# A change to a kernel

A Trainium2 kernel in raw Bass. Each change is traced through the code before it is run; then its result is given, and at the end why.

## The inputs

From the reference program:

~~~python
kernel_name = 'mk_conv_seq_d1_conv_nchw256_r4_8aa79f'
~~~

The reference program's inputs, by name, type and shape:

~~~text
x: float32 [16, 64, 16, 16]
L0_conv_norm1_g: float32 [64]
L0_conv_norm1_b: float32 [64]
L0_conv_in_w: float32 [192, 64]
L0_conv_in_b: float32 [192]
L0_conv_out_w: float32 [64, 64]
L0_conv_out_b: float32 [64]
L0_conv_proj_w: float32 [64, 64]
L0_conv_proj_b: float32 [64]
L0_conv_norm2_g: float32 [64]
L0_conv_norm2_b: float32 [64]
L0_conv_fc1_w: float32 [256, 64]
L0_conv_fc1_b: float32 [256]
L0_conv_fc2_w: float32 [64, 256]
L0_conv_fc2_b: float32 [64]
~~~

## The kernel

This version passes the check below. Parts that the changes do not touch are left out, as marked.

~~~python
from contextlib import ExitStack
import numpy as np
import concourse.bass as bass
from concourse import mybir
F32 = mybir.dt.float32
F32R = mybir.dt.float32r
ALU = mybir.AluOpType
ACT = mybir.ActivationFunctionType
AX = mybir.AxisListType
B, C, HH, WW = 16, 64, 16, 16
WIN, SHIFT = 8, 4
HEADS = 8
D = C // HEADS
HIDDEN = 4 * C
EPS = 1e-6
P = 128
TOK = HH * WW
TILES = B // 2
L = WIN * WIN
BLK = TOK // P
GRP = BLK * 2
SLOTS = 4
RG = SLOTS * D
M2 = HIDDEN // P
STEP = 2 * TOK
STEPS = TILES // 2
ALL = TILES * TOK
QB = 4
VB = 5
# ... lines 30 to 36 stand in the diff
E_SLOT = E_ONES + 2
E_ROW = E_SLOT + SLOTS
E_G1 = E_ROW + 2
# ... lines 40 to 46 stand in the diff
            return ctx.enter_context(nc.sbuf_tensor(name, shape, dtype))
        def bank(name, n=1):
            return ctx.enter_context(nc.psum_tensor(name, [P, n, 512], F32))
        def sem(name):
            return ctx.enter_context(nc.semaphore(name))
# ... lines 52 to 59 stand in the diff
        ones2 = early[:, E_ONES:E_ONES + 2]
        slot_mask = early[:, E_SLOT:E_SLOT + SLOTS]
        row_mask = early[:, E_ROW:E_ROW + 2]
        g1 = early[:, E_G1:E_G1 + 1]
        g2 = early[:, E_G1 + 1:E_G1 + 2]
        w_in_t = early[:, E_IN:EARLY]
        w_fc1_t = late[:, 0:HIDDEN]
        w_fc2_t = late[:, HIDDEN:HIDDEN + M2 * C]
        w_v_x = late[0:C, HIDDEN + M2 * C:HIDDEN + M2 * C + P]
        out_w_x = late[0:C, HIDDEN + M2 * C + P:HIDDEN + M2 * C + 2 * P]
        proj_w_t = late[0:C, HIDDEN + M2 * C + 2 * P:LATE]
        mean_w = sb("mean_w", [C, P])
        w_scaled = sb("w_scaled", [P, 3 * C])
        w_qkv = sb("w_qkv", [P, 3 * C])
        b_qk = sb("b_qk", [P, 1])
        b_v = sb("b_v", [P, 1])
        w_out = sb("w_out", [P, 2, C])
# ... lines 77 to 80 left out
        minus_sel = sb("minus_sel", [P, 4, 2, L], F32R)
        zeros = sb("zeros", [P, P])
# ... lines 83 to 87 left out
        xhat = sb("xhat", [P, 2, TOK])
        xn = sb("xn", [P, 2, TOK])
        qk = sb("qk", [P, QB, 2, TOK])
        masked = sb("masked", [P, QB, SLOTS, 2, TOK])
        vz = sb("vz", [P, VB, 2, BLK, HEADS, 4 * D])
# ... lines 93 to 99 left out
        attn = sb("attn", [P, TOK])
        y_all = sb("y_all", [P, ALL])
        y_sq = sb("y_sq", [P, TOK])
        y_msq = sb("y_msq", [P, BLK, 2])
        y_var = sb("y_var", [P, BLK, 2])
        rstd2 = sb("rstd2", [P, BLK, 2])
        z_all = sb("z_all", [P, ALL])
        hidden = sb("hidden", [P, 2, M2, 2, STEP])
        result = sb("result", [P, 2, STEP])
# ... lines 109 to 118 stand in the diff
        half_set = sem("half_set")
# ... lines 120 to 125 stand in the diff
        w_in_scaled = sem("w_in_scaled")
        w_in_mean_done = sem("w_in_mean_done")
        w_qkv_made = sem("w_qkv_made")
# ... lines 129 to 133 left out
        w_fc1_made = sem("w_fc1_made")
        x_stats_done = sem("x_stats_done")
        x_moments_done = sem("x_moments_done")
        x_var_done = sem("x_var_done")
        x_rstd_done = sem("x_rstd_done")
# ... lines 139 to 148 stand in the diff
        max_found = sem("max_found")
        max_transposed = sem("max_transposed")
# ... lines 151 to 165 left out
        y_rstd_spread = sem("y_rstd_spread")
        z_done = sem("z_done")
        fc1_done = sem("fc1_done")
# ... lines 169 to 175 left out
            return next(i for i, (a, b) in enumerate(XTOK) if a <= k < b)
        def tile_ok(k):
# ... lines 178 to 183 stand in the diff
        @block.sync
        def _(sp):
            def mask_heads(k, dst, src, done):
                b = k % QB
                sp.wait_ge(qk_copied, k + 1)
                if k < QB:
                    sp.wait_ge(masked_zeroed[k], 1)
                else:
                    sp.wait_ge(scores_shifted, 2 * (k - QB) + 2)
                for h in range(SLOTS):
                    sp.dma_start(masked[dst + h:dst + C:SLOTS, b, h], qk[src + h:src + C:SLOTS, b]).then_inc(done, 16)
            for i, (a, b) in enumerate(XTOK[:2]):
                sp.dma_start(x_tok[:, a * TOK:b * TOK], x_tok_d[:, a * TOK:b * TOK]).then_inc(xtok_loaded[i], 16)
            mask_heads(0, C, 0, q_masked[0])
            for k in range(1, TILES):
                mask_heads(k, 0, C, k_masked[k % QB])
                mask_heads(k, C, 0, q_masked[k % QB])
            for s in range(STEPS):
                sp.wait_ge(result_done, s + 1)
                sp.dma_start(out_d[:, s * STEP:(s + 1) * STEP], result[:, s % 2]).then_inc(stored[s], 16)
# ... lines 204 to 206 left out
        def _(pe):
            def warm_up(products):
                for _ in range(products):
# ... lines 210 to 239 stand in the diff
                t = slice((2 * n + u) * L, (2 * n + u + 1) * L)
                return nc.tensor.matmul(ps[L * u:L * u + L, g, n * TOK:(n + 1) * TOK], qk[r:r + RG, b, w, t],
# ... lines 242 to 256 stand in the diff
                scores_ready(k, w)
# ... lines 258 to 268 stand in the diff
                            ins = score_unit(ps_s, 0, qk, k, w, n, g, u)
                    if n == BLK - 1:
# ... lines 271 to 277 stand in the diff
                    for g in range(2):
                        for u in range(2):
                            score_unit(ps_t, C, qk, j, w, n, g, u)
            def shift_scores(k, w):
                if w == 0:
                    pe.wait_ge(max_spread, k + 1)
                if k + w == 0:
                    pe.wait_ge(minus_sel_made, 1)
                for g in range(2):
                    ins = nc.tensor.matmul(ps_t[:, g, :], minus_sel[:, 2 * w + g].rearrange("q u j -> q (u j)"),
                                           max_x[:, k % 2, :], start=False, stop=True, skip_group_check=True)
                ins.then_inc(scores_shifted, 1)
            def weigh_values(k, w):
                pe.wait_ge(probs_done, 2 * k + w + 1)
                if w == 0:
                    pe.wait_ge(v_copied, 2 * k + 2)
                    if k >= 1:
# ... lines 295 to 301 stand in the diff
                            c = ((g * BLK + n) * SLOTS + h) * L
                            ins = nc.tensor.matmul(u5[32 * h:32 * h + 32, w, n, :, g, :],
                                                   vz[:, k % VB, w, n, SLOTS * g + h, :], probs[:, w, c:c + L],
                                                   start=True, stop=True, tile_position=(0, 32 * h))
                ins.then_inc(values_weighed, 1)
            def project_out(k):
# ... lines 308 to 320 stand in the diff
                pe.wait_ge(y_squared, k + 1)
                for n in range(BLK):
                    for s in range(2):
                        for j in range(4):
                            c = n * P + 32 * j
                            src = y_sq[:, c:c + 32] if s else y_all[:, k * TOK + c:k * TOK + c + 32]
                            ins = nc.tensor.matmul(ps_o[32 * j:32 * j + 32, 0, 4 * n + 2 * s:4 * n + 2 * s + 2], src, ones2,
                                                   start=True, stop=True, tile_position=(0, 32 * j))
                ins.then_inc(y_summed, 1)
            def y_spread(k):
                pe.wait_ge(y_rstd_done, k + 1)
                if k < TILES - 2:
                    pe.wait_ge(v_copied, 2 * min(k + AHEAD + 3, TILES))
                elif k == TILES - 2:
                    pe.wait_ge(sums_transposed, TILES)
# ... lines 336 to 348 stand in the diff
                    pe.wait_ge(gelu_done, 2 * (s - 1) + m + 1)
                for w in range(2):
                    r = slice(C * w, C * w + C)
                    ins = nc.tensor.matmul(ps_h[m][:, w, :], w_fc1[r, m * P:(m + 1) * P],
                                           z_all[r, s * STEP:(s + 1) * STEP],
                                           start=True, stop=True, tile_position=(C * w, 0))
                ins.then_inc(fc1_done, 1)
            def fc2(s):
                pe.wait_ge(gelu_done, 2 * s + 2)
                if s >= 2:
                    pe.wait_ge(result_done, s - 1)
                for m in range(M2):
                    for w in range(2):
                        ins = nc.tensor.matmul(ps_t[C * w:C * w + C, s % 2, :], w_fc2_t[:, m * C:(m + 1) * C],
                                               hidden[:, s % 2, m, w, :], start=(m == 0), stop=(m == M2 - 1),
                                               tile_position=(0, C * w))
# ... lines 365 to 370 stand in the diff
                                     start=True, stop=True)
                for m in range(M2):
                    nc.tensor.matmul(ps_o[:, 0, C + 1 + m:C + 2 + m], w_fc1_t[0:C, m * P:(m + 1) * P],
                                     vec[0:C, B2:B2 + 1], start=True, stop=True)
                nc.tensor.matmul(ps_o[:, 0, C + 3:C + 4], w_v_x, vec[0:C, B1:B1 + 1],
                                 start=True, stop=True).then_inc(late_products_done, 1)
            def fc1_mean():
                pe.wait_ge(w_fc1_scaled, 1)
                nc.tensor.matmul(ps_o[:, 0, TOK:2 * TOK], mean_w[:], w_fc1_s[0:C, :],
                                 start=True, stop=True).then_inc(w_fc1_mean_done, 1)
            def bias_of_v():
                pe.wait_ge(late_weights_made, 5)
                for w in range(2):
# ... lines 384 to 458 stand in the diff
            fc1(3, 1)
            fc2(3)
        @block.vector
        def _(dve):
            def groups(ap):
                return ap.rearrange("q (n c) -> q n c", n=GRP)
            def ln1_stats(k):
# ... lines 466 to 469 left out
                for n in range(GRP):
                    c = k * TOK + n * C
                    nc.vector.bn_stats(stats1[:, b, n, :], x_tok[:, c:c + C]).then_inc(x_stats_done, 1)
                dve.wait_ge(x_stats_done, GRP * k + GRP)
                for n in range(GRP):
                    ins = nc.vector.bn_aggr(mv1[:, b, n, :], stats1[:, b, n, :])
                ins.then_inc(x_moments_done, 1)
            def find_max(k, w):
                dve.wait_ge(scores_done, 2 * k + w + 1)
# ... lines 479 to 485 stand in the diff
                if k >= 1:
                    dve.wait_ge(max_spread, k)
                nc.vector.transpose(max_t[:], row_max[:]).then_inc(max_transposed, 1)
            def normalise(k):
# ... lines 490 to 492 left out
                nc.vector.transpose(sums[:].rearrange("q n r -> q (n r)"), ps_u[:, 0, :]).then_inc(sums_transposed, 1)
                dve.wait_ge(sums_transposed, k + 1)
                nc.vector.reciprocal(recip[:], sums[:, :, 2 * D:2 * D + 2]).then_inc(recip_done, 1)
# ... lines 496 to 498 left out
                nc.vector.tensor_tensor(attn_tok[:].rearrange("q n (u d) -> q n u d", u=2),
                                        sums[:, :, 0:2 * D].rearrange("q n (u d) -> q n u d", u=2),
                                        recip[:].unsqueeze(3).to_broadcast([P, 16, 2, D]),
                                        op=ALU.mult).then_inc(attn_scaled, 1)
# ... lines 503 to 505 left out
                nc.vector.transpose(attn[:], attn_tok[:].rearrange("q n e -> q (n e)")).then_inc(attn_done, 1)
            def residual(k):
# ... lines 508 to 511 left out
                nc.vector.scalar_tensor_tensor(y_all[:, tokens(k)], ps_o[:, 0, 0:TOK], b_out[:, 0:1], x_ch[:, tokens(k)],
                                               op0=ALU.add, op1=ALU.add).then_inc(y_done, 1)
            def ln2_var(k):
# ... lines 515 to 518 left out
                o = ps_o[:, 0, 0:8].rearrange("q (n s w) -> q n s w", n=BLK, s=2)
                nc.vector.scalar_tensor_tensor(y_var[:], o[:, :, 1, :], EPS, y_msq[:],
                                               op0=ALU.add, op1=ALU.subtract).then_inc(y_var_done, 1)
            def ln2_scale(k):
# ... lines 523 to 533 stand in the diff
                    nc.vector.tensor_scalar(w_out[:, u, :], ps_o[:, 0, 0:C], row_mask[:, u:u + 1], None,
                                            op0=ALU.mult).then_inc(late_weights_made, 1)
                nc.vector.tensor_tensor(b_fc1[:], ps_o[:, 0, C + 1:C + 1 + M2], vec[:, FC1B:FC1B + M2],
                                        op=ALU.add).then_inc(late_weights_made, 1)
                nc.vector.tensor_tensor(b_out[:], ps_o[:, 0, C:C + 1], vec[:, PROJB:PROJB + 1],
                                        op=ALU.add).then_inc(late_weights_made, 1)
                nc.vector.tensor_tensor(b_v[:], ps_o[:, 0, C + 3:C + 4], vec[:, BV:BV + 1],
                                        op=ALU.add).then_inc(late_weights_made, 1)
                nc.vector.tensor_scalar(w_fc1_s[:], w_fc1_t, g2, None, op0=ALU.mult).then_inc(w_fc1_scaled, 1)
            def late_bias():
                dve.wait_ge(late_weights_made, 5)
                dve.wait_ge(late_products_done, 2)
                nc.vector.tensor_tensor(b_out[:], b_out[:], ps_o[:, 0, C + 4:C + 5], op=ALU.add).then_inc(late_weights_made, 1)
                dve.wait_ge(w_fc1_mean_done, 1)
                dve.wait_ge(w_fc1_scaled, 1)
# ... lines 549 to 555 stand in the diff
            def finish(s):
                dve.wait_ge(fc2_done, s + 1)
# ... lines 558 to 560 left out
                nc.vector.scalar_tensor_tensor(result[:, s % 2, :], ps_t[:, s % 2, :], vec[:, FC2B:FC2B + 1],
                                               y_all[:, s * STEP:(s + 1) * STEP],
                                               op0=ALU.add, op1=ALU.add).then_inc(result_done, 1)
            def slot(t):
                if tile_ok(t + 1):
                    find_max(t + 1, 0)
                if tile_ok(t + AHEAD + 2):
                    ln1_stats(t + AHEAD + 2)
                if tile_ok(t - 1):
                    normalise(t - 1)
                if tile_ok(t - 2):
                    ln2_var(t - 2)
                if tile_ok(t + 1):
# ... lines 574 to 577 left out
                if tile_ok(t - 1):
                    residual(t - 1)
                if tile_ok(t - 2):
# ... lines 581 to 587 stand in the diff
                                    op0=ALU.mult, op1=ALU.mult)
            nc.vector.tensor_scalar(w_scaled[:, C:3 * C], w_in_t[:, C:3 * C], g1, None,
                                    op0=ALU.mult).then_inc(w_in_scaled, 1)
            dve.wait_ge(bias_product_done, 1)
            nc.vector.tensor_scalar(b_qk[:], ps_o[:, 0, 0:1], vec[:, BQK:BQK + 1], vec[:, QS:QS + 1],
                                    op0=ALU.add, op1=ALU.mult).then_inc(b_qk_made, 1)
            dve.wait_ge(w_in_mean_done, 1)
            dve.wait_ge(w_in_scaled, 1)
# ... lines 596 to 608 stand in the diff
                slot(t)
            ln2_var(TILES - 2)
            normalise(TILES - 1)
            ln2_scale(TILES - 2)
            residual(TILES - 1)
            ln2_var(TILES - 1)
            finish(0)
            ln2_scale(TILES - 1)
# ... lines 617 to 619 left out
        @block.scalar
        def _(act):
# ... lines 622 to 647 stand in the diff
                if k >= 1:
                    act.wait_ge(values_weighed, 2 * (k - 1) + w + 1)
                nc.scalar.activation(probs[:, w, :], ps_t[:].rearrange("q g c -> q (g c)"), ACT.Exp).then_inc(probs_done, 1)
# ... lines 651 to 653 left out
                    act.wait_ge(y_summed, k)
                nc.scalar.activation(y_sq[:], y_all[:, tokens(k)], ACT.Square).then_inc(y_squared, 1)
# ... lines 656 to 664 stand in the diff
                    act.wait_ge(y_var_done, k)
                nc.scalar.activation(y_msq[:], ps_o[:, 0, 0:8].rearrange("q (n s w) -> q n s w", n=BLK, s=2)[:, :, 0, :],
                                     ACT.Square).then_inc(y_msq_done, 1)
            def gelu(s, m):
# ... lines 669 to 673 left out
                nc.scalar.activation(hidden[:, s % 2, m], ps_h[m][:], ACT.Gelu,
                                     bias=b_fc1[:, m:m + 1]).then_inc(gelu_done, 1)
            def slot(t):
                exponentiate(t, 0)
                if tile_ok(t + AHEAD):
                    copy_qk(t + AHEAD)
                    copy_v(t + AHEAD)
                if tile_ok(t - 2):
                    square_mean(t - 2)
                exponentiate(t, 1)
                if tile_ok(t + AHEAD + 1):
                    copy_xn(t + AHEAD + 1)
# ... lines 686 to 691 stand in the diff
                    act.dma_start(late[:], late_d).then_inc(late_loaded, 16)
            act.dma_start(x_ch[:], x_ch_d).then_inc(xch_loaded, 16)
# ... lines 694 to 711 stand in the diff
            square_y(TILES - 1)
            gelu(0, 1)
            square_mean(TILES - 1)
# ... lines 715 to 718 left out
        def _(pool):
            def groups(ap):
                return ap.rearrange("q (n c) -> q n c", n=GRP)
            def ln1_rstd(k):
                b = k % 2
                pool.wait_ge(x_moments_done, k + 1)
                nc.gpsimd.tensor_scalar(var1[:, b, :], mv1[:, b, :, 1], 1.0, EPS,
                                        op0=ALU.mult, op1=ALU.add).then_inc(x_var_done, 1)
                pool.wait_ge(x_var_done, k + 1)
                nc.gpsimd.tensor_tensor(rstd1[:, b, :], var1[:, b, :], minus_half[:], op=ALU.pow).then_inc(x_rstd_done, 1)
            def ln1_scale(k):
                b = k % 2
                pool.wait_ge(x_rstd_done, k + 1)
                if k >= 2:
                    pool.wait_ge(x_transposed, k - 1)
                nc.gpsimd.tensor_tensor(groups(xhat[:, b, :]), groups(x_tok[:, tokens(k)]),
                                        rstd1[:, b, :].unsqueeze(2).to_broadcast([P, GRP, C]),
                                        op=ALU.mult).then_inc(x_scaled, 1)
            def spread_max(k):
# ... lines 738 to 740 left out
                nc.gpsimd.tensor_tensor(max_x[:, k % 2, :].rearrange("q (n i) -> q n i", n=16),
                                        max_t[:].unsqueeze(1).to_broadcast([P, 16, 32]),
                                        spread16.unsqueeze(2).to_broadcast([P, 16, 32]),
                                        op=ALU.mult).then_inc(max_spread, 1)
            def ln2_rstd(k):
# ... lines 746 to 748 left out
                nc.gpsimd.tensor_tensor(rstd2[:].rearrange("q n w -> q (n w)"), y_var[:].rearrange("q n w -> q (n w)"),
                                        minus_half[:], op=ALU.pow).then_inc(y_rstd_done, 1)
            def zero_values(b):
                nc.gpsimd.memset(vz[:, b].rearrange("q w n h e -> q (w n h e)"), 0.0).then_inc(vz_zeroed, 1)
            def slot(t):
                if tile_ok(t + AHEAD + 2):
                    ln1_rstd(t + AHEAD + 2)
                    ln1_scale(t + AHEAD + 2)
                if tile_ok(t - 2):
                    ln2_rstd(t - 2)
                if tile_ok(t + 1):
                    spread_max(t + 1)
            def zero_masked(b):
# ... lines 762 to 782 stand in the diff
            for t in range(TILES):
                slot(t)
            ln2_rstd(TILES - 2)
            ln2_rstd(TILES - 1)
def kernel(**inputs):
    import concourse.bacc as bacc
    from concourse.bass_utils import run_bass_kernel_spmd
    a = {k.replace("L0_conv_", ""): np.asarray(v) for k, v in inputs.items()}
    f = a["x"].dtype
    xr = np.roll(a["x"], (-SHIFT, -SHIFT), (2, 3)).reshape(2, TILES, C, HH // WIN, WIN, WW // WIN, WIN)
    x_ch = xr.transpose(0, 2, 1, 3, 5, 4, 6).reshape(P, ALL)
    x_tok = xr.transpose(5, 4, 6, 1, 3, 0, 2).reshape(P, ALL)
    q = np.arange(P)
    ident = np.eye(P, dtype=f)
    row_ch = (q // D // 2 % 2 * SLOTS + q // 32) * D + q % D
    qk_ch = (q % C // 32 * SLOTS + q % SLOTS) * D + q % 32 // SLOTS
    slot_mask = np.zeros((P, SLOTS), f)
    slot_mask[q, q % SLOTS] = 1
    in_w = np.concatenate([a["in_w"][qk_ch[:C]], a["in_w"][C + qk_ch[:C]], a["in_w"][2 * C:]], 0)
    sel8 = np.zeros((P, 4, 2), f)
    sel8[q, q % 32 // 8, q // L] = -1
    spread16 = np.zeros((P, 8, 2), f)
    spread16[q, q % 8, q // 32 % 2] = 1
    ones2 = np.zeros((P, 2), f)
    ones2[q, q // C] = 1.0 / C
    row_mask = np.zeros((P, 2), f)
    row_mask[q, q // D % 2] = 1
    def twice(v):
        return np.concatenate([v, v], 0)
    in_b = a["in_b"]
    q_scale = np.where(q < C, float(D) ** -0.5, 1.0).astype(f)
# ... lines 814 to 820 stand in the diff
                           twice(a["in_w"][2 * C:].T[:, row_ch]), twice(a["out_w"][:, row_ch]),
# ... lines 822 to 828 stand in the diff
    swin_block_kernel(nc, *args)
    r = run_bass_kernel_spmd(nc, [arrays], core_ids=[0])
    out = np.asarray(r.results[0]["out_d"]).reshape(2, C, TILES, HH // WIN, WW // WIN, WIN, WIN)
    out = out.transpose(0, 2, 1, 3, 5, 4, 6).reshape(B, C, HH, WW)
    return np.roll(out, (SHIFT, SHIFT), (2, 3))
~~~

## The check

Each version is built for the chip and then run in the instruction-level simulator with its race detector on. The run must end, and the outputs must be finite and agree with the reference within bounds. A version can fail by a data race, a semaphore race, a deadlock, NaN or inf, wrong values, a read of memory that it has not written, or a refusal by the build. The simulator fills memory that was never written with NaN and refuses most reads of bytes that still belong to an earlier tile. The race detector takes semaphore waits and drains, with what follows from them, as order. Queue order serves between TensorE's matmuls and transposes, except in the row-tile case below; on another engine it does not order a compute instruction's write after an earlier compute instruction's read, whatever the distance. It also counts as data races, when nothing orders them, two engines on one PSUM bank and 32-partition quadrant, reads included; two matmuls from different row tiles of one tiling mode into one bank and quadrant; and two Pool instructions in which different Q7 cores both read or both write the same 16 partitions, the cores being counted from each operand's start partition. A wait on an engine's compute instruction covers its earlier compute instructions. Most reads of SBUF or PSUM bytes last written under another tensor's name are refused, padding included.

## Change 1, to the kernel above

~~~diff
--- before.py
+++ after.py
@@ -30,7 +30,7 @@
 AHEAD = 3
 NV = 10
 B1, BQK, QS, BV, OUTB, PROJB, B2, FC2B, FC1B = 0, 1, 2, 3, 4, 5, 6, 7, 8
-E_VEC = P
+E_VEC = 0
 E_SEL = E_VEC + NV
 E_SPREAD = E_SEL + 8
 E_ONES = E_SPREAD + 16
@@ -40,7 +40,7 @@
 E_IN = E_G1 + 2
 EARLY = E_IN + 3 * C
 LATE = HIDDEN + M2 * C + 2 * P + C
-def swin_block_kernel(nc, x_tok_d, x_ch_d, early_d, late_d, out_d):
+def swin_block_kernel(nc, x_tok_d, x_ch_d, early_d, ident_d, late_d, out_d):
     ctx = ExitStack()
     with ctx:
         def sb(name, shape, dtype=F32):
@@ -52,8 +52,9 @@
         x_tok = sb("x_tok", [P, ALL])
         x_ch = sb("x_ch", [P, ALL])
         early = sb("early", [P, EARLY])
+        ident_sb = sb("ident_sb", [P, P])
+        ident = ident_sb[:]
         late = sb("late", [P, LATE])
-        ident = early[:, 0:P]
         vec = early[:, E_VEC:E_VEC + NV]
         sel8 = early[:, E_SEL:E_SEL + 8]
         spread16 = early[:, E_SPREAD:E_SPREAD + 16]
@@ -109,10 +110,11 @@
         ps_s = bank("ps_s", 2)
         ps_t = bank("ps_t", 2)
         ps_m = bank("ps_m", 2)
-        ps_u = bank("ps_u")
-        ps_o = bank("ps_o")
+        ps_uo = bank("ps_uo", 2)
+        ps_u, ps_o = ps_uo[:, 0:1, :], ps_uo[:, 1:2, :]
         ps_h = [ps_s, ps_m]
         early_loaded = sem("early_loaded")
+        ident_loaded = sem("ident_loaded")
         late_loaded = sem("late_loaded")
         xch_loaded = sem("xch_loaded")
         zeros_set = sem("zeros_set")
@@ -120,6 +122,7 @@
         mean_w_set = sem("mean_w_set")
         masked_zeroed = [sem(f"masked_zeroed{i}") for i in range(QB)]
         vz_zeroed = sem("vz_zeroed")
+        vz_zeroed_act = sem("vz_zeroed_act")
         vz_set = sem("vz_set")
         bias_product_done = sem("bias_product_done")
         b_qk_made = sem("b_qk_made")
@@ -139,10 +142,13 @@
         x_scaled = sem("x_scaled")
         x_transposed = sem("x_transposed")
         xn_copied = sem("xn_copied")
-        qkv_projected = sem("qkv_projected")
+        qk_projected = sem("qk_projected")
+        v_projected = sem("v_projected")
+        qk_first_copied = sem("qk_first_copied")
         qk_copied = sem("qk_copied")
         v_copied = sem("v_copied")
-        k_masked_first = sem("k_masked_first")
+        k_masked_dve = sem("k_masked_dve")
+        k_masked_act = sem("k_masked_act")
         k_masked = [sem(f"k_masked{i}") for i in range(QB)]
         q_masked = [sem(f"q_masked{i}") for i in range(QB)]
         scores_done = sem("scores_done")
@@ -178,6 +184,10 @@
             return 0 <= k < TILES
         def tokens(k):
             return slice(k * TOK, (k + 1) * TOK)
+        def proj_bank(k):
+            return ps_uo if k == 1 else ps_m
+        def score_bank(k, w):
+            return ps_t if k == 0 and w == 1 else ps_s
         def spread_bank(k):
             return ps_m[:, 1, :] if k < TILES - 2 else ps_u[:, 0, :]
         block = ctx.enter_context(nc.Block())
@@ -210,30 +220,44 @@
                     nc.tensor.matmul(ps_t[:, 0, 0:P], zeros[:], zeros[:], start=True, stop=True)
             def x_transpose(k):
                 pe.wait_ge(x_scaled, k + 1)
-                if k >= 1:
+                if k == 0:
+                    pe.wait_ge(ident_loaded, 16)
+                if k == 1:
+                    pe.wait_ge(b_qk_made, 1)
+                    pe.wait_ge(w_qkv_made, 1)
+                if k == 2:
+                    pe.wait_ge(v_copied, 4)
+                if k >= 3:
                     pe.wait_ge(v_copied, 2 * k)
                 for n in range(BLK):
-                    ins = nc.tensor.transpose(ps_m[:, 0, n * P:(n + 1) * P],
+                    ins = nc.tensor.transpose(proj_bank(k)[:, 0, n * P:(n + 1) * P],
                                               xhat[:, k % 2, n * P:(n + 1) * P], ident)
                 ins.then_inc(x_transposed, 1)
-            def project_qkv(k):
+            def project_qk(k):
                 pe.wait_ge(xn_copied, k + 1)
                 if k >= AHEAD + 3:
                     pe.wait_ge(z_done, k - AHEAD - 2)
                 for w in range(2):
                     r = slice(C * w, C * w + C)
                     for s in range(2):
-                        nc.tensor.matmul(ps_m[C * s:C * s + C, w, 0:TOK], w_qkv[r, C * s:C * s + C], xn[r, k % 2, :],
-                                         start=True, stop=True, tile_position=(C * w, C * s))
+                        ins = nc.tensor.matmul(proj_bank(k)[C * s:C * s + C, w, 0:TOK], w_qkv[r, C * s:C * s + C],
+                                               xn[r, k % 2, :], start=True, stop=True, tile_position=(C * w, C * s))
+                ins.then_inc(qk_projected, 1)
+            def project_v(k):
+                if k == 0:
+                    pe.wait_ge(qk_copied, 1)
                 for n in range(BLK):
                     for w in range(2):
                         r = slice(C * w, C * w + C)
                         for u in range(2):
                             t = slice((2 * n + u) * L, (2 * n + u + 1) * L)
-                            ins = nc.tensor.matmul(ps_m[C * u:C * u + C, w, TOK + n * C:TOK + (n + 1) * C],
+                            ins = nc.tensor.matmul(proj_bank(k)[C * u:C * u + C, w, TOK + n * C:TOK + (n + 1) * C],
                                                    xn[r, k % 2, t], w_qkv[r, 2 * C:3 * C],
                                                    start=True, stop=True, tile_position=(C * w, C * u))
-                ins.then_inc(qkv_projected, 1)
+                ins.then_inc(v_projected, 1)
+            def project_qkv(k):
+                project_qk(k)
+                project_v(k)
             def score_unit(ps, base, stationary, k, w, n, g, u):
                 b = k % QB
                 r = base + RG * g
@@ -242,15 +266,18 @@
                                         masked[r:r + RG, b, :, w, t], start=(n == 0), stop=True,
                                         skip_group_check=True, tile_position=(r, L * u))
             def scores_ready(k, w):
-                if w == 0 and k == 0:
-                    pe.wait_ge(k_masked_first, 2)
+                if k == 0:
+                    pe.wait_ge(k_masked_dve, w + 1)
+                    pe.wait_ge(k_masked_act, w + 1)
                 elif w == 0:
                     pe.wait_ge(k_masked[k % QB], 64 * (k // QB) + (64 if k % QB else 0))
-                if k + w >= 1:
+                if k >= 1:
                     pe.wait_ge(max_found, 2 * k + w)
             def scores_t_ready(k, w):
                 if w == 0:
                     pe.wait_ge(q_masked[k % QB], 64 * (k // QB) + 64)
+                if k + w == 0:
+                    pe.wait_ge(max_found, 2)
                 if k + w >= 1:
                     pe.wait_ge(probs_done, 2 * k + w)
             def scores(k, w):
@@ -258,11 +285,11 @@
                 for n in range(BLK):
                     for g in range(2):
                         for u in range(2):
-                            ins = score_unit(ps_s, 0, qk, k, w, n, g, u)
+                            ins = score_unit(score_bank(k, w), 0, qk, k, w, n, g, u)
                 ins.then_inc(scores_done, 1)
-            def scores_both(k, w, j):
+            def scores_both(k, w, j, v):
                 scores_ready(k, w)
-                scores_t_ready(j, w)
+                scores_t_ready(j, v)
                 for n in range(BLK):
                     for g in range(2):
                         for u in range(2):
@@ -271,7 +298,7 @@
                         ins.then_inc(scores_done, 1)
                     for g in range(2):
                         for u in range(2):
-                            score_unit(ps_t, C, qk, j, w, n, g, u)
+                            score_unit(ps_t, C, qk, j, v, n, g, u)
             def scores_t(j, w):
                 scores_t_ready(j, w)
                 for n in range(BLK):
@@ -295,7 +322,7 @@
                         pe.wait_ge(sums_transposed, k)
                     if k == 0:
                         pe.wait_ge(vz_set, 2)
-                u5 = ps_u[:].rearrange("q o (w n e g i) -> q (o w) n e g i", w=2, n=BLK, e=2, g=2)
+                u5 = ps_u[:, 0, :].rearrange("q (w n e g i) -> q w n e g i", w=2, n=BLK, e=2, g=2)
                 for g in range(2):
                     for n in range(BLK):
                         for h in range(SLOTS):
@@ -308,13 +335,15 @@
                 pe.wait_ge(attn_done, k + 1)
                 if k == 0:
                     pe.wait_ge(late_weights_made, 6)
+                    pe.wait_ge(w_fc1_made, 1)
                 if k >= 1:
                     pe.wait_ge(y_var_done, k)
                 o4 = ps_o[:, 0, 0:TOK].rearrange("q (n u i) -> q n u i", n=BLK, u=2)
                 for u in range(2):
-                    for w in range(2):
-                        ins = nc.tensor.matmul(o4[C * w:C * w + C, :, u, :], w_out[:, u, :], attn[:, w * P:(w + 1) * P],
-                                               start=True, stop=True, tile_position=(0, C * w))
+                    for j in range(4):
+                        w, c = j // 2, 32 * (j % 2)
+                        ins = nc.tensor.matmul(o4[32 * j:32 * j + 32, :, u, :], w_out[:, u, c:c + 32],
+                                               attn[:, w * P:(w + 1) * P], start=True, stop=True, tile_position=(0, 32 * j))
                 ins.then_inc(out_projected, 1)
             def y_sum(k):
                 pe.wait_ge(y_done, k + 1)
@@ -336,13 +365,13 @@
                 else:
                     pe.wait_ge(z_done, k)
                 for n in range(BLK):
-                    for w in range(2):
-                        ins = nc.tensor.matmul(spread_bank(k)[C * w:C * w + C, n * P:(n + 1) * P],
-                                               rstd2[:, n, w:w + 1].to_broadcast([P, C]), ident,
-                                               start=True, stop=True, tile_position=(0, C * w))
+                    for j in range(4):
+                        ins = nc.tensor.matmul(spread_bank(k)[32 * j:32 * j + 32, n * P:(n + 1) * P],
+                                               rstd2[:, n, j // 2:j // 2 + 1].to_broadcast([P, 32]), ident,
+                                               start=True, stop=True, tile_position=(0, 32 * j))
                 ins.then_inc(y_rstd_spread, 1)
             def fc1(s, m):
-                pe.wait_ge(z_done, 2 * s + 2)
+                pe.wait_ge(z_done, TILES - 2 if s == 0 and m == 1 else 2 * s + 2)
                 if s == 0:
                     pe.wait_ge(w_fc1_made, 1)
                 if s >= 1:
@@ -365,6 +394,7 @@
                 ins.then_inc(fc2_done, 1)
             def late_products():
                 pe.wait_ge(late_loaded, 16)
+                pe.wait_ge(v_copied, 2)
                 nc.tensor.matmul(ps_o[:, 0, 0:C], out_w_x, proj_w_t, start=True, stop=True)
                 for w in range(2):
                     nc.tensor.matmul(ps_o[C * w:C * w + C, 0, C:C + 1], proj_w_t, vec[0:C, OUTB:OUTB + 1],
@@ -384,75 +414,81 @@
                     ins = nc.tensor.matmul(ps_o[C * w:C * w + C, 0, C + 4:C + 5], w_out[:, 0, :], b_v[:],
                                            start=True, stop=True)
                 ins.then_inc(late_products_done, 1)
+            def first_slot():
+                scores_t(0, 0)
+                x_transpose(2)
+                shift_scores(0, 0)
+                late_products()
+                project_qkv(2)
+                scores_both(1, 0, 0, 1)
+                shift_scores(0, 1)
+                x_transpose(3)
+                weigh_values(0, 0)
+                scores(1, 1)
+                fc1_mean()
+                bias_of_v()
+                project_qkv(3)
+                x_transpose(4)
             def slot(t):
                 more = tile_ok(t + 1)
                 if more:
-                    scores_both(t + 1, 0, t)
+                    scores_both(t + 1, 0, t, 0)
                 else:
                     scores_t(t, 0)
                 shift_scores(t, 0)
                 if tile_ok(t + AHEAD):
                     project_qkv(t + AHEAD)
-                if tile_ok(t - 1):
-                    weigh_values(t - 1, 1)
-                if tile_ok(t - 2):
+                weigh_values(t - 1, 1)
+                if t >= 2:
                     y_sum(t - 2)
                 if more:
-                    scores_both(t + 1, 1, t)
+                    scores_both(t + 1, 1, t, 1)
                 else:
+                    fc1(0, 0)
                     scores_t(t, 1)
                 shift_scores(t, 1)
-                if t == 0:
-                    fc1_mean()
-                    bias_of_v()
                 if tile_ok(t + AHEAD + 1):
                     x_transpose(t + AHEAD + 1)
                 weigh_values(t, 0)
-                if tile_ok(t - 1):
-                    project_out(t - 1)
-                if tile_ok(t - 2):
+                project_out(t - 1)
+                if t >= 2:
                     y_spread(t - 2)
             pe.wait_ge(zeros_set, 1)
             warm_up(8)
             pe.wait_ge(early_loaded, 16)
             nc.tensor.matmul(ps_o[:, 0, 0:1], w_in_t[0:C, 0:2 * C], vec[0:C, B1:B1 + 1],
                              start=True, stop=True).then_inc(bias_product_done, 1)
-            warm_up(4)
+            warm_up(2)
             pe.wait_ge(mean_w_set, 1)
             pe.wait_ge(w_in_scaled, 1)
             nc.tensor.matmul(ps_u[:, 0, 0:3 * C], mean_w[:], w_scaled[0:C, :],
                              start=True, stop=True).then_inc(w_in_mean_done, 1)
-            warm_up(6)
+            warm_up(4)
             x_transpose(0)
-            warm_up(2)
+            warm_up(1)
             pe.wait_ge(w_qkv_made, 1)
-            project_qkv(0)
-            pe.wait_ge(b_qk_made, 1)
-            late_products()
+            project_qk(0)
             warm_up(4)
             x_transpose(1)
-            warm_up(2)
+            scores(0, 0)
             project_qkv(1)
-            scores(0, 0)
-            x_transpose(2)
             scores(0, 1)
-            project_qkv(2)
-            x_transpose(3)
-            for t in range(TILES):
+            project_v(0)
+            first_slot()
+            for t in range(1, TILES):
                 slot(t)
             weigh_values(TILES - 1, 1)
             y_sum(TILES - 2)
-            fc1(0, 0)
+            fc1(0, 1)
+            fc1(1, 0)
             y_spread(TILES - 2)
             project_out(TILES - 1)
-            fc1(0, 1)
-            fc1(1, 0)
-            y_sum(TILES - 1)
             fc2(0)
             fc1(1, 1)
+            y_sum(TILES - 1)
             fc1(2, 0)
+            fc2(1)
             y_spread(TILES - 1)
-            fc2(1)
             fc1(2, 1)
             fc1(3, 0)
             fc2(2)
@@ -479,7 +515,7 @@
                 if k >= 1:
                     dve.wait_ge(max_transposed, k)
                 nc.vector.tensor_reduce(row_max[:, 16 * w:16 * w + 16],
-                                        ps_s[:].rearrange("q g (h j) -> q (g h) j", j=L),
+                                        score_bank(k, w)[:].rearrange("q g (h j) -> q (g h) j", j=L),
                                         axis=AX.X, op=ALU.max).then_inc(max_found, 1)
             def transpose_max(k):
                 dve.wait_ge(max_found, 2 * k + 2)
@@ -523,11 +559,15 @@
                 dve.wait_ge(y_rstd_spread, k + 1)
                 nc.vector.tensor_tensor(z_all[:, tokens(k)], y_all[:, tokens(k)], spread_bank(k)[:, 0:TOK],
                                         op=ALU.mult).then_inc(z_done, 1)
-            def mask_k_first():
-                dve.wait_ge(qk_copied, 1)
-                for h in range(2):
-                    ins = nc.vector.tensor_scalar(masked[0:C, 0, h], qk[C:P, 0], slot_mask[C:P, h:h + 1], None, op0=ALU.mult)
-                ins.then_inc(k_masked_first, 1)
+            def mask_k_first(w):
+                if w == 0:
+                    dve.wait_ge(qk_first_copied, 1)
+                else:
+                    dve.wait_ge(qk_copied, 1)
+                for h in range(3):
+                    ins = nc.vector.tensor_scalar(masked[0:C, 0, h, w], qk[C:P, 0, w], slot_mask[C:P, h:h + 1], None,
+                                                  op0=ALU.mult)
+                ins.then_inc(k_masked_dve, 1)
             def late_weights():
                 dve.wait_ge(late_products_done, 1)
                 for u in range(2):
@@ -549,7 +589,8 @@
                 nc.vector.tensor_tensor(w_fc1[:], w_fc1_s[:], ps_o[:, 0, TOK:2 * TOK],
                                         op=ALU.subtract).then_inc(w_fc1_made, 1)
             def set_ones():
-                dve.wait_ge(vz_zeroed, VB)
+                dve.wait_ge(vz_zeroed, 1)
+                dve.wait_ge(vz_zeroed_act, VB - 1)
                 v = vz[:].rearrange("q b w n h e -> q (b w n h) e")
                 for u in range(2):
                     nc.vector.memset(v[L * u:L * u + L, :, 2 * D + u:2 * D + u + 1], 1.0).then_inc(vz_set, 1)
@@ -581,7 +622,8 @@
                     ln2_scale(t - 2)
             nc.vector.memset(zeros[:], 0.0).then_inc(zeros_set, 1)
             nc.vector.memset(mean_w[:], 1.0 / C).then_inc(mean_w_set, 1)
-            nc.vector.memset(masked[:, 0].rearrange("q h w t -> q (h w t)"), 0.0).then_inc(masked_zeroed[0], 1)
+            for b in (0, 3):
+                nc.vector.memset(masked[:, b].rearrange("q h w t -> q (h w t)"), 0.0).then_inc(masked_zeroed[b], 1)
             ln1_stats(0)
             dve.wait_ge(early_loaded, 16)
             nc.vector.tensor_scalar(w_scaled[:, 0:C], w_in_t[:, 0:C], g1, float(D) ** -0.5,
@@ -596,13 +638,13 @@
             nc.vector.tensor_tensor(w_qkv[:], w_scaled[:], ps_u[:, 0, 0:3 * C], op=ALU.subtract).then_inc(w_qkv_made, 1)
             ln1_stats(1)
             ln1_stats(2)
-            mask_k_first()
-            late_weights()
+            mask_k_first(0)
+            mask_k_first(1)
             find_max(0, 0)
             ln1_stats(3)
             find_max(0, 1)
             transpose_max(0)
-            nc.vector.memset(masked[:, 3].rearrange("q h w t -> q (h w t)"), 0.0).then_inc(masked_zeroed[3], 1)
+            late_weights()
             set_ones()
             ln1_stats(4)
             for t in range(TILES):
@@ -622,26 +664,36 @@
             def copy_xn(k):
                 act.wait_ge(x_transposed, k + 1)
                 if k >= 2:
-                    act.wait_ge(qkv_projected, k - 1)
-                nc.scalar.activation(xn[:, k % 2, :], ps_m[:, 0, 0:TOK], ACT.Copy).then_inc(xn_copied, 1)
+                    act.wait_ge(v_projected, k)
+                nc.scalar.activation(xn[:, k % 2, :], proj_bank(k)[:, 0, 0:TOK], ACT.Copy).then_inc(xn_copied, 1)
             def copy_qk(k):
-                act.wait_ge(qkv_projected, k + 1)
-                if k == 0:
-                    act.wait_ge(b_qk_made, 1)
+                if k >= 2:
+                    act.wait_ge(v_projected, k + 1)
+                else:
+                    act.wait_ge(v_projected, 1)
                 if k >= QB:
                     act.wait_ge(scores_shifted, 2 * (k - QB) + 2)
-                nc.scalar.activation(qk[:, k % QB], ps_m[:, :, 0:TOK], ACT.Identity,
+                nc.scalar.activation(qk[:, k % QB], proj_bank(k)[:, :, 0:TOK], ACT.Identity,
                                      bias=b_qk[:, 0:1]).then_inc(qk_copied, 1)
+            def copy_qk_first():
+                act.wait_ge(qk_projected, 1)
+                act.wait_ge(b_qk_made, 1)
+                for w in range(2):
+                    nc.scalar.activation(qk[:, 0, w], ps_m[:, w, 0:TOK], ACT.Identity,
+                                         bias=b_qk[:, 0:1]).then_inc(qk_copied if w else qk_first_copied, 1)
             def copy_v(k):
+                if k == 0:
+                    act.wait_ge(v_projected, 2)
                 if k < VB:
-                    act.wait_ge(vz_zeroed, k + 1)
+                    act.wait_ge(vz_zeroed, 1)
+                    act.wait_ge(vz_zeroed_act, VB - 1)
                 if k >= VB:
                     act.wait_ge(values_weighed, 2 * (k - VB) + 2)
                 for u in range(2):
                     r = slice(L * u, L * u + L)
                     nc.scalar.activation(
                         vz[r, k % VB, :, :, :, D * u:D * u + D].rearrange("q w n h d -> q w (n h) d"),
-                        ps_m[r, :, TOK:TOK + P].rearrange("q w (m d) -> q w m d", d=D),
+                        proj_bank(k)[r, :, TOK:TOK + P].rearrange("q w (m d) -> q w m d", d=D),
                         ACT.Copy).then_inc(v_copied, 1)
             def exponentiate(k, w):
                 act.wait_ge(scores_shifted, 2 * k + w + 1)
@@ -656,9 +708,9 @@
             def mask_k_first():
                 act.wait_ge(qk_copied, 1)
                 act.wait_ge(masked_zeroed[0], 1)
-                for h in range(2, SLOTS):
-                    ins = nc.scalar.activation(masked[0:C, 0, h], qk[C:P, 0], ACT.Copy, scale=slot_mask[C:P, h:h + 1])
-                ins.then_inc(k_masked_first, 1)
+                for w in range(2):
+                    nc.scalar.activation(masked[0:C, 0, 3, w], qk[C:P, 0, w], ACT.Copy,
+                                         scale=slot_mask[C:P, 3:4]).then_inc(k_masked_act, 1)
             def square_mean(k):
                 act.wait_ge(y_summed, k + 1)
                 if k >= 1:
@@ -686,6 +738,7 @@
                 if tile_ok(t - 1):
                     square_y(t - 1)
             act.dma_start(early[:], early_d).then_inc(early_loaded, 16)
+            act.dma_start(ident_sb[:], ident_d).then_inc(ident_loaded, 16)
             for i, (a, b) in enumerate(XTOK[2:], 2):
                 act.dma_start(x_tok[:, a * TOK:b * TOK], x_tok_d[:, a * TOK:b * TOK]).then_inc(xtok_loaded[i], 16)
                 if i == 2:
@@ -694,18 +747,27 @@
             act.wait_ge(early_loaded, 16)
             nc.scalar.activation(minus_sel[:].rearrange("q a u j -> q (a u) j"), sel8.unsqueeze(2).to_broadcast([P, 8, L]),
                                  ACT.Copy).then_inc(minus_sel_made, 1)
+            act.wait_ge(zeros_set, 1)
+            for b in range(1, VB):
+                nc.scalar.activation(vz[:, b].rearrange("q w n h e -> q (w n h e)"), zeros[:, 0:1].to_broadcast([P, 1024]),
+                                     ACT.Copy).then_inc(vz_zeroed_act, 1)
             copy_xn(0)
-            copy_qk(0)
+            copy_qk_first()
             mask_k_first()
-            copy_v(0)
             copy_xn(1)
             copy_qk(1)
             copy_v(1)
+            copy_v(0)
             copy_xn(2)
+            exponentiate(0, 0)
             copy_qk(2)
             copy_v(2)
+            exponentiate(0, 1)
             copy_xn(3)
-            for t in range(TILES):
+            copy_qk(3)
+            copy_v(3)
+            copy_xn(4)
+            for t in range(1, TILES):
                 slot(t)
             square_mean(TILES - 2)
             gelu(0, 0)
@@ -762,21 +824,13 @@
                 nc.gpsimd.memset(masked[:, b].rearrange("q h w t -> q (h w t)"), 0.0).then_inc(masked_zeroed[b], 1)
             nc.gpsimd.memset(minus_half[:], -0.5).then_inc(half_set, 1)
             zero_masked(1)
+            zero_masked(2)
+            zero_values(0)
             pool.wait_ge(half_set, 1)
-            ln1_rstd(0)
-            ln1_scale(0)
-            zero_values(0)
-            ln1_rstd(1)
-            ln1_scale(1)
-            ln1_rstd(2)
-            ln1_scale(2)
-            zero_values(1)
-            zero_masked(2)
-            ln1_rstd(3)
-            ln1_scale(3)
+            for k in range(4):
+                ln1_rstd(k)
+                ln1_scale(k)
             pool.wait_ge(early_loaded, 16)
-            for b in range(2, VB):
-                zero_values(b)
             spread_max(0)
             ln1_rstd(4)
             ln1_scale(4)
@@ -814,7 +868,7 @@
     vecs = np.stack([twice(a["norm1_b"]), np.concatenate([in_b[:C][qk_ch[:C]], in_b[C:2 * C][qk_ch[:C]]]), q_scale, in_b[2 * C:][row_ch],
                      twice(a["out_b"]), twice(a["proj_b"]), twice(a["norm2_b"]),
                      twice(a["fc2_b"]), a["fc1_b"][:P], a["fc1_b"][P:]], 1)
-    early = np.concatenate([ident, vecs, sel8.reshape(P, 8), spread16.reshape(P, 16), ones2, slot_mask, row_mask,
+    early = np.concatenate([vecs, sel8.reshape(P, 8), spread16.reshape(P, 16), ones2, slot_mask, row_mask,
                             twice(a["norm1_g"])[:, None], twice(a["norm2_g"])[:, None], twice(in_w.T)], 1)
     late = np.concatenate([twice(a["fc1_w"].T),
                            a["fc2_w"].T.reshape(M2, P, C).transpose(1, 0, 2).reshape(P, M2 * C),
@@ -822,7 +876,7 @@
                            twice(a["proj_w"].T)], 1)
     nc = bacc.Bacc("TRN2", target_bir_lowering=False, num_devices=1)
     arrays, args = {}, []
-    for name, v in (("x_tok_d", x_tok), ("x_ch_d", x_ch), ("early_d", early), ("late_d", late)):
+    for name, v in (("x_tok_d", x_tok), ("x_ch_d", x_ch), ("early_d", early), ("ident_d", ident), ("late_d", late)):
         arrays[name] = np.ascontiguousarray(v)
         args.append(nc.dram_tensor(name, v.shape, mybir.dt.from_np(v.dtype), kind="ExternalInput").ap())
     args.append(nc.dram_tensor("out_d", (P, ALL), F32, kind="ExternalOutput").ap())
~~~

### Trace

**Step 1. The hunks in order.**
- `E_VEC = 0`: the `early` offsets lose the identity.
- Signature: gains `ident_d`. New tensor `ident_sb` [128,128].
- PSUM: `ps_u` and `ps_o` become slices of `ps_uo` (2 banks).
- New semaphores: `ident_loaded`, `vz_zeroed_act`, `qk_projected`, `v_projected`, `qk_first_copied`, `k_masked_dve`, `k_masked_act`.
- `proj_bank(1)` is `ps_uo`. `score_bank(0,1)` is `ps_t`.
- PE: `project_qkv` is split. `scores_ready`, `scores_t_ready` and `scores_both(…, v)` change. `project_out` and `y_spread` use 32-column tiles. `first_slot` is new and the tail is reordered.
- DVE: `find_max` bank, `mask_k_first(w)`, `set_ones` waits, memset of masked 0 and 3, late `late_weights`.
- ACT: `copy_xn`, `copy_qk`, `copy_qk_first`, `copy_v`, mask h=3, zeroing of vz 1..4, new prologue.
- Pool: fewer memsets. Host: arrays and argument order.

**Step 2. Host layout and space.** `early` is now vecs (10), sel8, spread16, ones2, slot_mask, row_mask, g1, g2, in_w, which matches offsets starting at `E_VEC = 0`. The arrays go x_tok, x_ch, early, ident, late, then out, matching the signature. `early` loses the 128 columns that `ident_sb` takes, so SBUF is level. PSUM is 2+2+2+2 = 8 banks. `pe.wait_ge(ident_loaded, 16)` stands in `x_transpose(0)`, ahead of every PE use of `ident`.

**Step 3. Is `ps_uo` free for tile 1?** Bank 0 held the mean product read into `w_qkv`; bank 1 held the bias product read into `b_qk`. `x_transpose(1)` waits for `b_qk_made` 1 and `w_qkv_made` 1, and `project_qkv(1)` follows on PE. Later, `late_products` writes `ps_o` and waits `v_copied` 2. The first two increments now come from `copy_v(1)`, which follows `copy_qk(1)` on ACT, so both readers are finished. `weigh_values(0,0)` writes `ps_u` after `x_transpose(2)` has waited `v_copied` 4. In `ps_o`, row tile 64 of `project_qkv(1)` and row tile 0 of `late_products` are separated by that same wait.

**Step 4. Reversed order of tiles 0 and 1.** `v_projected` runs: 1 = tile 1, 2 = tile 0, 3 = tile 2. `copy_qk(1)` and `copy_v(1)` need 1; `copy_v(0)` waits 2; `copy_qk(2)` waits 3. `copy_xn(2)` overwrites xn slot 0 and waits 2, after `project_v(0)`. `copy_xn(3)` waits 3, after tile 1. In the middle, `copy_xn(5)` waits 5, tiles 0..4 projected. All increments come from PE in order, so no value is ambiguous. `weigh_values(0,0)`'s own wait of 2 would name tile 1's copy, but the earlier wait of 4 covers tile 0.

**Step 5. `ps_m` at tile 0.** `project_qk(0)` fills columns 0:256 of both banks. `copy_qk_first` reads bank 0, then 1. Can `project_v(0)` collide with those reads? It waits `qk_copied` 1, which only the w=1 copy raises, and a wait on an engine's compute instruction covers its earlier compute instructions. Bank w has row tile 64w in both halves, so row tiles do not mix. `x_transpose(2)` waits `v_copied` 4, after `copy_v(0)`.

**Step 6. First masks.** DVE writes h=0..2 and ACT h=3, on partitions 0:64; SP's DMAs write 64:128. Is DVE's own memset of masked 0 ordered before its masks? `qk_first_copied` follows ACT's wait on `b_qk_made`, a later DVE instruction than the memset, so it is. `scores(0,w)` waits w+1 on both semaphores, each raised once per w. The DVE operation has one SBUF tensor and a scalar on the same start quadrant; nothing there can form the two-input hang that the Trainium skill's VectorE page describes.

**Step 7. Score banks.** `scores(0,0)` goes to `ps_s`, `scores(0,1)` to `ps_t`, and `find_max` uses the same `score_bank`. `scores_t(0,0)` then writes `ps_t` from row tiles 64 and 96 where 0 and 32 wrote. `pe.wait_ge(max_found, 2)` orders both the read and the earlier writes. No warm-up stands between. `start=(n == 0)` clears the bits again; by the Trainium skill's PSUM page the n=1 columns then overwrite. `scores_both(1,0,0,1)` waits `max_found` 2 and `probs_done` 1, after `exponentiate(0,0)`. `scores(1,1)` waits `max_found` 3. `scores_done` reaches 4 in the old order.

**Step 8. Does the prologue deadlock?**
- PE reaches `shift_scores(0,0)`, needing `max_spread` 1. Pool needs `ln1_rstd(3)` (DVE's `ln1_stats(3)`, between the two `find_max`) and `ln1_scale(3)` (`x_transposed` 2, done), then `max_transposed` 1, which precedes `late_weights`.
- `late_weights` needs `late_products`, next on PE. `set_ones`, `ln1_stats(4)`, Pool's `ln1_scale(4)` (`x_transposed` 3) and finally `x_transpose(4)` follow.
- ACT runs `copy_xn(2)`, `exponentiate(0,0)`, tile 2's copies, `exponentiate(0,1)`, `copy_xn(3)`. PE issues `shift_scores(0,1)` before `x_transpose(3)`, whose `v_copied` 6 is tile 2's.
- `weigh_values(0,0)` needs `vz_set`, which `set_ones` gives before DVE's slot 0. `scores(1,1)` needs only `find_max(1,0)`, first in that slot.
- The call to `late_bias` is in omitted lines. Its products now come after `scores(1,1)`, whose only DVE need is at the head of the slot.

**Step 9. vz.** ACT zeros slots 1..4 with 1024 elements each (2·2·8·32), after `zeros_set`. Pool zeros slot 0. `copy_v` and `set_ones` wait for all five. The copies write columns 8u:8u+8 and the ones column 16+u, so they are disjoint.

**Step 10. Pool reuse.** `ln1_rstd(2)` rewrites `rstd1` slot 0 after `ln1_scale(0)` read it. The wait on `x_rstd_done` 2 in `ln1_scale(1)` names an instruction issued after that read, so it covers it. For var1, `x_rstd_done` 1 suffices.

**Step 11. 32-column tiles.** In `project_out`, j=3 gives w=1, c=32, output partitions 96:128 = 64w+c; out is [32,2,64] against 128 moving columns. In `y_spread` j//2 selects w. `project_out(0)` now also waits `w_fc1_made`, which DVE's read of `ps_o` 256:512 raises.

**Step 12. Slot 7 and tail.**
- `fc1(0,0)` writes `ps_s`; `shift_scores(7,0)` has already waited `max_spread` 8, after `max_found` 16.
- `fc1(0,1)` writes `ps_m` and waits `z_done` 6, after the last spread read there; `y_spread(5)` waited `v_copied` 16.
- `fc1(1,0)` needs gelu(0,0), after `square_mean(6)`, whose `y_sum(6)` is earlier.
- `y_spread(6)` and `project_out(7)` need `normalise(7)`. `fc2(0)` needs gelu(0,1), behind `square_y(7)`, whose `residual(7)` needs `project_out(7)`, already issued.
- `y_sum(7)` precedes `fc1(2,0)`, which needs gelu(1,0) behind `square_mean(7)`. `fc2(1)` needs gelu(1,1), with `fc1(1,1)` already issued. `y_spread(7)` waits `z_done` 7. `fc1_done` order is unchanged.

**Step 13. Weighing.** No step leaves a fault. The riskiest new access is `scores(0,1)` in `ps_t`, followed by `scores_t(0,0)` from other row tiles; `pe.wait_ge(max_found, 2)` closes it. Next comes tile 1 in `ps_uo`, closed by `b_qk_made`, `w_qkv_made` and `v_copied`. Remaining doubt lies in the omitted lines. The forecast is a pass.

Verdict before the run: it passes the check (chance of passing: 83 in 100).

### Result

The version passed the check. It also gave the right result on a Trainium2 chip.

## Why change 1 passed

A near version failed with a data race:

~~~text
PsumBankConflict: PSUM bank conflict (core 0): PE WRITE(ps_m) and the earlier DVE READ(ps_m) both use PSUM bank 5, partitions 0-31, and nothing orders them: the earlier instruction is DVE instruction #159 and engine PE is only synchronized with DVE instructions through #158.
Prior Instruction I-1648 : DVE TensorTensor wait:S[y_rstd_spread]>=6 out=[dt.float32@z_all_set+1280:[[2048, 128], [1, 256]]] in=[dt.float32@y_all_set+1280:[[2048, 128], [1, 256]], dt.float32@ps_m_set+512:[[1024, 128], [1, 256]]] op=AluOpType.mult  update:S[z_done]++1
[cut]
~~~

From that version to this one:

~~~diff
--- before.py
+++ after.py
@@ -372,5 +372,5 @@
                 ins.then_inc(y_rstd_spread, 1)
             def fc1(s, m):
-                pe.wait_ge(z_done, 2 * s + 2)
+                pe.wait_ge(z_done, TILES - 2 if s == 0 and m == 1 else 2 * s + 2)
                 if s == 0:
                     pe.wait_ge(w_fc1_made, 1)
~~~

The near version broke in the tail. There `fc1(0, 1)` writes both banks of `ps_m`, while `ln2_scale(5)` may still be reading `spread_bank(5)`, which is `ps_m[:, 1, :]`. The change moved `fc1(0, 1)` ahead of `y_spread(TILES - 2)`. Before the change, that call's `pe.wait_ge(sums_transposed, TILES)` came first. `normalise(TILES - 1)`, which raises it, is issued on DVE after slot 7's `ln2_scale(5)`, so the wait covered the read.

With that cover gone, the near version's `2 * s + 2` asks only for `z_done` 2 at s = 0. Its message names the pair: a PE write to `ps_m` and DVE #159, the read at `ps_m_set+512` with `y_all_set+1280`, which is 5 × 256 and so tile 5, raising `z_done`. PE was ordered only through #158. That is likely `residual(6)`, reached through `y_sum(6)`.

The printed version waits `TILES - 2 if s == 0 and m == 1`, so `z_done` 6, which #159 itself raises. Tiles 6 and 7 spread through `ps_u`, so tile 5 is the last such reader.

The rule is in the check's text and the message: two engines on one PSUM bank and 32-partition quadrant need an order. The Trainium skill's PSUM page calls such a collision a hardware error. The near version on a chip: not run.

The trace in hindsight. The forecast was right. Step 12 decided it: `fc1(0,1)` "waits `z_done` 6, after the last spread read there", the very wait the near version lacked. Step 13 ranked `scores(0,1)` and tile 1 in `ps_uo` as riskier, and left this wait out of its ranking.



Step 8 rested on left-out lines for the place of `late_bias` and for the waits inside `spread_max`. Step 12 did so for where `gelu(1, 0)` stands after `square_mean(TILES - 1)`. The pass settles that these places neither deadlock nor race in the simulator, and the chip run gave the right result.

To carry over. When a matmul into a reused PSUM bank is moved ahead of another call on TensorE, list the waits in the call it passed and check that its own wait, or one that TensorE has already passed, still covers the last reader of that bank on another engine.
